# A change to a kernel

A Trainium2 kernel in raw Bass. Each change is traced through the code before it is run; then its result is given, and at the end why.

## The inputs

From the reference program:

~~~python
kernel_name = 'mk_vit_tower_cls_d1_tok_img768_r4_f1ec3d'
~~~

The reference program's inputs, by name, type and shape:

~~~text
x: float32 [64, 3, 96, 96]
cls_tok: float32 [1, 1, 192]
L0_tok_W: float32 [192, 768]
L0_tok_b: float32 [192]
L0_attn_qkv_w: float32 [576, 192]
L0_attn_qkv_b: float32 [576]
L0_attn_ln_g: float32 [192]
L0_attn_ln_b: float32 [192]
L0_ffn_f_know: float32 [128, 192, 128]
L0_ffn_r_know: float32 [128, 128, 192]
L0_ffn_W_fk: float32 [192, 64]
L0_ffn_b_fk: float32 [64]
L0_ffn_W_rk: float32 [192, 64]
L0_ffn_b_rk: float32 [64]
L0_ffn_emb_fk: float32 [128, 64]
L0_ffn_emb_rk: float32 [128, 64]
~~~

## The kernel

This version passes the check below. Parts that the changes do not touch are left out, as marked.

~~~python
import numpy as np
import concourse.bass as bass
from concourse import mybir
from contextlib import ExitStack
F32 = mybir.dt.float32
BF16 = mybir.dt.bfloat16
I32 = mybir.dt.int32
U32 = mybir.dt.uint32
ALU = mybir.AluOpType
ACT = mybir.ActivationFunctionType
AX = mybir.AxisListType
BATCH, CH, IMG, PATCH = 64, 3, 96, 16
HP = IMG // PATCH
TOK = HP * HP + 1
D = 192
DH = D // 2
HEADS, HD = 12, 16
HEADS_PER_QUAD = 4
QUADS = HEADS // HEADS_PER_QUAD
HALVES = 2
LN_EPS = 1e-5
BETA = 0.2
SCALE = HD ** -0.5
G_IMG = 8
GROUPS = BATCH // G_IMG
TILES = G_IMG // 2
SPAN = 64 + TOK
PAD = TOK + 2
SUB = G_IMG // 2 * CH * HP
LINE = PATCH * IMG
VG = 3
VGROUPS = HEADS // VG
VW = HD + 1
EXPERTS, RANK, DS, TOPK = 128, 128, 64, 4
TOKENS = BATCH * TOK
ROWS = 128
TTILES = -(-TOKENS // ROWS)
PTOK = TTILES * ROWS
LAST = TOKENS - (TTILES - 1) * ROWS
DONE = [TOKENS if g == GROUPS - 1 else (g + 1) * G_IMG * TOK for g in range(GROUPS)]
READY = [0] + [DONE[g] // ROWS for g in range(GROUPS - 1)] + [TTILES]
BATCHES = ((0, READY[4]), (READY[4], TTILES))
W = 64
SPREAD = max(hi - lo for lo, hi in BATCHES)
MAX_BLOCKS = (SPREAD * ROWS * TOPK + EXPERTS * (W - 1)) // W
SB = 2
RING = 4
BODY = SB * RING
OWNED = BODY * ROWS // W
STEPS = -(-MAX_BLOCKS // OWNED)
BLOCKS = STEPS * OWNED
SLOTS = BLOCKS * W
PHASES = ((0, 0), (0, 1), (1, 0), (1, 1))
DEPTH = (4, 2)
CHUNK = 16
def tiles_of(g):
    return list(range(READY[g - 1], READY[g])) if g >= 1 else []
def ring_order():
    uses = [("pixels", 0, u) for u in range(4)]
    uses += [("project", 0, n) for n in range(2)] + [("pixels", 1, u) for u in range(4)]
    for g in range(GROUPS + 1):
        if g + 1 < GROUPS:
            uses += [("project", g + 1, n) for n in range(2)]
        uses += [("turned", t, 0) for t in tiles_of(g)]
        if g + 2 < GROUPS:
            uses += [("pixels", g + 2, u) for u in range(4)]
        uses += [("logits", t, 0) for t in tiles_of(g)]
    return {use: n for n, use in enumerate(uses)}
ZEROED = (3, 3, 4, 4)
RING_USE = ring_order()
SLOTTED = {6: [0, 1, 2, 3], 7: [4, 5, 6, 7, 8]}
SCATTERED = {g: SLOTTED.get(g, []) for g in range(GROUPS - 1)}
def tower(nc, x, cls_tok, tok_w, tok_b, qkv_w, qkv_b, ln_g, ln_b,
          f_know, r_know, w_fk, b_fk, w_rk, b_rk, emb_fk, emb_rk, out):
    ctx = ExitStack()
    with ctx:
        phase = [ctx]
        def sb(name, shape, dt=F32):
            return phase[0].enter_context(nc.sbuf_tensor(name, shape, dt))
        def sem(name):
            return ctx.enter_context(nc.semaphore(name))
        bank = [ctx.enter_context(nc.psum_tensor(f"bank{i}", [128, 512], F32)) for i in range(8)]
        h2_dram = nc.dram_tensor("h2_dram", [PTOK, D], F32, kind="Internal").ap()
        wide_dram = [nc.dram_tensor(f"wide_dram{b}", [SLOTS, D], F32, kind="Internal").ap() for b in range(2)]
        mid_dram = [nc.dram_tensor(f"mid_dram{b}", [SLOTS, RANK], F32, kind="Internal").ap() for b in range(2)]
        ident = sb("ident", [128, 128])
        ones = sb("ones", [128, 128])
        before = sb("before", [128, 128], BF16)
        after = sb("after", [128, 128], BF16)
# ... lines 90 to 114 left out
        tmp_col = sb("tmp_col", [128, 1])
        phase[0] = ExitStack()
        tok_nat = sb("tok_nat", [DH, 2, CH * PATCH * PATCH])
        qkv_nat = sb("qkv_nat", [DH, 6, D])
# ... lines 119 to 124 left out
        emb_y = sb("emb_y", [128, 2])
        emb_t = sb("emb_t", [128, 2])
        emb_n1 = sb("emb_n1", [128, 2])
        emb_inv = sb("emb_inv", [128, 2])
        emb_nrm = sb("emb_nrm", [128, 2, DS])
        embT = sb("embT", [DS, 2, EXPERTS])
        wr_nat = sb("wr_nat", [DH, 2, 2, DS])
        wrT = sb("wrT", [DS, 2, D])
        br_col = sb("br_col", [DS, 2])
        phase[0].close()
        phase[0] = ctx
        x2b = sb("x2b", [ROWS, SPREAD, D])
        rank = [sb("rank0", [ROWS, BATCHES[0][1], 2 * EXPERTS])]
        phase[0] = ExitStack()
        rank.append(sb("rank1", [ROWS, SPREAD, 2 * EXPERTS]))
        phase[0].close()
        phase[0] = ExitStack()
        gat = [sb(f"gat{i}", [ROWS, TOPK, D]) for i in range(2)]
        acc = [sb(f"acc{i}", [ROWS, 2, D]) for i in range(2)]
        comb = [sb(f"comb{i}", [ROWS, RANK]) for i in range(2)]
        phase[0].close()
        phase[0] = ctx
        rank_room = sb("rank_room", [ROWS, SPREAD, 2 * EXPERTS])
        phase[0] = ExitStack()
        x2t = [sb(f"x2t{i}", [ROWS, D]) for i in range(3)]
        x2T = [sb(f"x2T{i}", [DH + 1, 2, ROWS]) for i in range(3)]
        logit = [sb(f"logit{i}", [ROWS, 2, EXPERTS]) for i in range(3)]
        escr = sb("escr", [ROWS, 2, EXPERTS])
        hot = [sb(f"hot{i}", [ROWS, 2, TOPK, EXPERTS], BF16) for i in range(3)]
        phase[0].close()
        phase[0] = ctx
        xs = [sb(f"xs{r}", [ROWS, SB, D]) for r in range(RING)]
        os_ = [sb(f"os{i}", [W, SB * ROWS // W, D]) for i in range(2)]
        xsT = [sb(f"xsT{i}", [128, SB * 256]) for i in range(2)]
        va = sb("va", [128, TILES + 3])
        rr = sb("rr", [128, TILES + 3])
        rt = sb("rt", [128, TILES + 3])
        top8 = [sb(f"top8_{i}", [ROWS, 2, 8]) for i in range(3)]
        idx8 = [sb(f"idx8_{i}", [ROWS, 2, 8], U32) for i in range(3)]
        nmax = [sb(f"nmax{i}", [ROWS, 2]) for i in range(3)]
        etop = sb("etop", [ROWS, 3, 2, TOPK])
        zsum = sb("zsum", [ROWS, 3, 2])
        s4 = sb("s4", [ROWS, 3, 2])
        den = sb("den", [ROWS, 3, 2])
        iden = sb("iden", [ROWS, 3, 2])
        pick = sb("pick", [ROWS, 2 * TOPK, EXPERTS])
        cnt_i = sb("cnt_i", [128, 2], I32)
        nblk_i = sb("nblk_i", [128, 2], I32)
# ... lines 173 to 175 left out
        diag = sb("diag", [128, 2, 128])
        base_b = sb("base_b", [128, 2 * EXPERTS])
        passed = sb("passed", [128, 2, BLOCKS], BF16)
        srank = sb("srank", [ROWS, 2 * EXPERTS])
        slotf = [sb(f"slotf{i}", [ROWS, 2 * TOPK]) for i in range(2)]
        phase[0] = ExitStack()
        lines = [sb(f"lines{s}", [SUB, LINE]) for s in range(2)]
        patches = [sb(f"patches{s}", [SUB, HALVES, HP, 128]) for s in range(2)]
# ... lines 184 to 186 left out
        ZW = 832
# ... lines 188 to 214 left out
        phase[0] = ExitStack()
        matrices = sb("matrices", [128, EXPERTS * 256])
        phase[0].close()
        phase[0] = ctx
# ... lines 219 to 236 left out
        queries_filled = sem("queries_filled")
# ... lines 238 to 259 left out
        cat_ready = sem("cat_ready")
        quad_ready = sem("quad_ready")
        v_filled = sem("v_filled")
        v_masked = sem("v_masked")
        scores_done = sem("scores_done")
# ... lines 265 to 280 left out
        logit_ready = sem("logit_ready")
        nmax_ready = sem("nmax_ready")
        exp_done = sem("exp_done")
        hot_ready = sem("hot_ready")
        rank_filled = sem("rank_filled")
        rank_copied = sem("rank_copied")
        hot_used = sem("hot_used")
        plan_ps = sem("plan_ps")
        plan_ev = [sem(f"plan_ev{b}") for b in range(2)]
        slot_ready = sem("slot_ready")
        scattered = [sem(f"scattered{t}") for t in range(BATCHES[0][1])] + [sem("scattered_rest")]
        f_loaded = sem("f_loaded")
        r_loaded = sem("r_loaded")
        xs_loaded = [[sem(f"xs_loaded{p}_{r}") for r in range(RING)] for p in range(4)]
        t_filled = [sem(f"t_filled{p}") for p in range(4)]
        t_copied = [sem(f"t_copied{p}") for p in range(4)]
        y_filled = [sem(f"y_filled{p}") for p in range(4)]
        y_copied = [sem(f"y_copied{p}") for p in range(4)]
        y_stored = [[sem(f"y_stored{p}_{r}") for r in range(RING)] for p in range(4)]
        experts_done = [sem(f"experts_done{p}") for p in range(4)]
        gathered = [[sem(f"gathered{p}_{i}") for i in range(2)] for p in range(2)]
        mid_ready = sem("mid_ready")
        mid_out = [sem(f"mid_out{i}") for i in range(2)]
        rows_ready = sem("rows_ready")
        rows_out = sem("rows_out")
        def take(engine):
            engine.sem_inc(taken, 1)
        block = ctx.enter_context(nc.Block())
        lines_view = x.rearrange("b c (hp r) w -> (b c hp) (r w)", r=PATCH)
        f_view = f_know.rearrange("n (p j) r -> p n (j r)", j=2)
        r_view = r_know.rearrange("n r d -> r n d")
        @block.sync
        def _(sp):
            sp.sem_inc(stored, 1)
            for p in range(4):
                for r in range(RING):
                    sp.sem_inc(y_stored[p][r], 1)
            sp.dma_start(lines[0][:], lines_view[0:SUB, :]).then_inc(lines_loaded[0], 16)
            sp.dma_start(lines[1][:], lines_view[SUB:2 * SUB, :]).then_inc(lines_loaded[1], 16)
# ... lines 320 to 325 left out
            for dst, src in (
# ... lines 327 to 334 left out
                    (br_col[:, 1:2], b_rk.rearrange("(p o) -> p o", o=1))):
                sp.dma_start(dst, src, allow_slow_non_contiguous=True).then_inc(w_loaded, 16)
            sp.wait_ge(consts, 1)
            sp.dma_start(h2_dram[TOKENS:PTOK, :], zeros[0:PTOK - TOKENS, 0:D]).then_inc(tail_zeroed, 16)
            def zero_slots(g):
                for i, dram, width, groups in ((0, wide_dram[0], D, range(0, 3)), (1, wide_dram[1], D, range(3, 6)),
                                               (2, mid_dram[0], RANK, range(0, 4)), (3, mid_dram[1], RANK, range(2, 6))):
                    if g in groups:
                        k = SLOTS * width // 128 // ZW // len(groups)
                        view = dram.rearrange("(p r) d -> p (r d)", p=128).rearrange("p (k z) -> p k z", z=ZW)
                        n = g - groups[0]
                        sp.dma_start(view[:, n * k:(n + 1) * k, :], zeros[:, None, :].to_broadcast([128, k, ZW]))\
                          .then_inc(zeroed[i], 16)
            def store_group(g):
                sp.wait_ge(h2_ready, TILES * (g + 1))
                for a in range(2):
                    rows = h2_dram[bass.ds(g * G_IMG * TOK, G_IMG * TOK), :]
                    view = rows.rearrange("(t a n) d -> n t a d", a=2, n=TOK)
                    sp.dma_start(view[:, :, a, :], h2[64 * a:64 * a + TOK]).then_inc(stored, 16)
            def load_lines(g1):
                for s in range(2):
                    sp.wait_ge(patches_ready, 2 * (g1 - 1) + s + 1)
                    row = g1 * (2 * SUB) + s * SUB
                    sp.dma_start(lines[s][:], lines_view[bass.ds(row, SUB), :]).then_inc(lines_loaded[s], 16)
            load_lines(1)
            load_lines(2)
            h2_tiles = h2_dram.rearrange("(t p) d -> p t d", p=ROWS)
            def reload(g):
                sp.wait_ge(stored, 32 * (g + 1) + 1)
                if g > 0:
                    sp.wait_ge(h2r_loaded, 16 * g)
                lo, hi = READY[g], READY[g + 1]
                sp.dma_start(h2r[:, lo:hi, :], h2_tiles[:, lo:hi, :]).then_inc(h2r_loaded, 16)
            sp.wait_ge(tail_zeroed, 16)
            def load_f(chunks):
                for n in chunks:
                    dst = matrices[0:DH, n * CHUNK * 256:(n + 1) * CHUNK * 256].rearrange("p (n k) -> p n k", k=256)
                    sp.dma_start(dst, f_view[:, n * CHUNK:(n + 1) * CHUNK, :]).then_inc(f_loaded, 16)
            for g in range(GROUPS):
                if g + 3 < GROUPS:
                    load_lines(g + 3)
                zero_slots(g)
                if g == GROUPS - 2:
                    sp.wait_ge(h_ready, 2 * GROUPS)
                    sp.wait_ge(ring_emptied, 2 + RING_USE["pixels", GROUPS - 1, 3] + 1)
                    load_f(range(0, 2))
                if g == GROUPS - 1:
                    for i in range(4):
                        sp.wait_ge(zeroed[i], 16 * ZEROED[i])
                    sp.wait_ge(scores_done, TILES * (GROUPS - 1))
                    sp.wait_ge(cat_ready, 2 * GROUPS)
                    sp.wait_ge(queries_filled, GROUPS)
                    sp.wait_ge(v_filled, 4 * GROUPS)
                    load_f(range(2, 4))
                store_group(g)
                reload(g)
            sp.wait_ge(res_used, GROUPS + 1)
            sp.wait_ge(stored, 32 * GROUPS + 1)
            load_f(range(4, EXPERTS // CHUNK))
            def expert_rows(ph):
                layer, b = PHASES[ph]
                src, width = ((wide_dram[b], D), (mid_dram[b], RANK))[layer]
                out_width = (RANK, D)[layer]
                used = sp.value_load(steps_used[0:1, b, layer:layer + 1], min_val=1, max_val=STEPS)
                def load(s, r):
                    rows = src[bass.ds((s * RING + r) * (SB * ROWS), SB * ROWS), :]
                    sp.dma_start(xs[r][:, :, 0:width], rows.rearrange("(k p) d -> p k d", p=ROWS))\
                      .then_inc(xs_loaded[ph][r], 16)
                for r in range(RING):
                    load(0, r)
                def store(s, r, copied):
                    sp.wait_ge(y_copied[ph], copied)
                    rows = wide_dram[b][bass.ds(s * (RING * SB * ROWS) + r * (SB * ROWS), SB * ROWS), 0:out_width]
                    sp.dma_start(rows.rearrange("(k p) d -> p k d", p=W), os_[r % 2][:, :, 0:out_width])\
                      .then_inc(y_stored[ph][r], 16)
                with sp.Fori(0, STEPS - 1) as s, sp.If(s + 1 < used):
                    for r in range(RING):
                        sp.wait_ge(t_filled[ph], s * RING + r + 1)
                        load(s + 1, r)
                        store(s, r, s * RING + (RING + r + 1))
                for r in range(RING):
                    store(used - 1, r, used * RING + (r + 1))
                for r in range(RING):
                    sp.wait_ge(y_stored[ph][r], used * 16 + 1)
                sp.sem_inc(experts_done[ph], 1)
            sp.wait_ge(plan_ev[0], 4)
            for t in range(*BATCHES[0]):
                sp.wait_ge(scattered[t], 64)
            sp.wait_ge(plan_ev[1], 4)
            expert_rows(0)
            sp.wait_ge(scattered[-1], 64 * (BATCHES[1][1] - BATCHES[1][0]))
            expert_rows(1)
            for n in range(0, EXPERTS, CHUNK):
                dst = matrices[:, n * D:(n + CHUNK) * D].rearrange("p (n k) -> p n k", k=D)
                sp.dma_start(dst, r_view[:, n:n + CHUNK, :]).then_inc(r_loaded, 16)
            for b in range(2):
                for i in range(2):
                    sp.wait_ge(mid_out[i], 64 * len(range(i, BATCHES[b][1], 2)))
                expert_rows(2 + b)
            for t in range(TTILES):
                n = ROWS if t < TTILES - 1 else LAST
                sp.wait_ge(rows_ready, t + 1)
                sp.dma_start(out[t * ROWS:t * ROWS + n, :], h2r[0:n, t, :]).then_inc(rows_out, 16)
            sp.wait_ge(rows_out, 16 * TTILES)
        @block.gpsimd
        def _(pool):
            step = [0]
            def link(ins):
                step[0] += 1
                ins.then_inc(pool_step, 1)
                pool.wait_ge(pool_step, step[0])
            pool.memset(zeros[:], 0.0).then_inc(consts, 1)
            link(pool.memset(ident[:], 0.0))
            link(pool.affine_select(out=ident[:], in_=ident[:], compare_op=ALU.not_equal, fill=1.0,
                                    base=0, pattern=[[-1, 128]], channel_multiplier=1))
            link(pool.iota(part_i[:], pattern=[[0, 1]], base=0, channel_multiplier=1))
            pool.memset(ones[:], 1.0).then_inc(consts, 1)
            def head_masks():
                link(pool.memset(head_mask[:], 1.0))
                link(pool.affine_select(out=head_mask[:], in_=head_mask[:], compare_op=ALU.is_ge, fill=0.0,
                                        base=0, pattern=[[-TOK, VG], [0, VW]], channel_multiplier=1))
                pool.affine_select(out=head_mask[:], in_=head_mask[:], compare_op=ALU.is_ge, fill=0.0,
                                   base=TOK - 1, pattern=[[TOK, VG], [0, VW]], channel_multiplier=-1)\
                    .then_inc(consts, 1)
# ... lines 459 to 473 left out
            def regroup(g1, s):
                pool.wait_ge(lines_loaded[s], 16 * (g1 + 1))
                take(pool)
                if not (isinstance(g1, int) and g1 == 0):
                    pool.wait_ge(ring_filled, RING_USE["pixels", g1 - 1, 2 * s + 1] + 1)
                    take(pool)
                for half in range(HALVES):
                    w = LINE // HALVES
                    src = lines[s][:, half * w:(half + 1) * w].rearrange("q (r w c) -> q w r c", r=8, c=PATCH)
                    dst = patches[s][:, half].rearrange("q w (r c) -> q w r c", c=PATCH)
                    last = pool.tensor_copy(dst, src)
                last.then_inc(patches_ready, 1)
            def sums(g, k):
# ... lines 487 to 497 left out
                else:
                    pool.wait_ge(cat_ready, 2 * g + 1)
                pool.tensor_tensor(qk_sum[64:128], half[:, :, 0:TOK], half[:, :, 2:PAD], ALU.add).then_inc(sums_ready, 1)
                pool.wait_ge(sums_ready, 2 * g + k + 1)
                pool.tensor_tensor(half[:, :, 1:1 + TOK], half[:, :, 1:1 + TOK], qk_sum[64:128], ALU.add)\
                    .then_inc(cat_ready, 1)
                if k == 1:
                    pool.wait_ge(cat_ready, 2 * g + 2)
            def residual(g):
                pool.wait_ge(h_ready, 2 * (g + 1))
                pool.wait_ge(res_used, g + 1)
                pool.tensor_tensor(h_res[:], h[:], v_bias[:, None, :].to_broadcast([SPAN, TILES, D]),
                                   ALU.add).then_inc(res_ready, 1)
            def group(g, more):
                if more > 0:
                    sums(g + 1, 0)
                    sums(g + 1, 1)
                    residual(g + 1)
                if more > 2:
                    for s in range(2):
                        regroup(g + 3, s)
# ... lines 519 to 530 left out
            def scatter_x2(b, t):
                if t == BATCHES[b][0]:
                    pool.wait_ge(zeroed[b], 16 * 3)
                pool.wait_ge(slot_ready, t + 1)
                if b == 1:
                    pool.wait_ge(xb_ready, t - BATCHES[1][0] + 1)
                take(pool)
                for e in range(TOPK):
                    pool.indirect_dma_start(wide_dram[b], bass.IndirectOffsetOnAxis(ap=slots[:, t, e:e + 1], axis=0),
                                            x2b[:, t - BATCHES[b][0], :], None)\
                        .then_inc(scattered[min(t, BATCHES[0][1])], 16)
            for g in range(GROUPS - 1):
                group(g, min(3, GROUPS - 1 - g))
                for t in SCATTERED[g]:
                    scatter_x2(0, t)
            def gather(layer, b, t):
                i = t % 2
                for e in range(TOPK):
                    k = layer * TOPK + e
                    pool.indirect_dma_start(gat[i][:, e, :], None, wide_dram[b],
                                            bass.IndirectOffsetOnAxis(ap=slots[:, t, k:k + 1], axis=0))\
                        .then_inc(gathered[layer][i], 16)
            def scatter_mid(b, t):
                pool.wait_ge(mid_ready, t + 1)
                take(pool)
                for e in range(TOPK):
                    pool.indirect_dma_start(mid_dram[b],
                                            bass.IndirectOffsetOnAxis(ap=slots[:, t, TOPK + e:TOPK + e + 1], axis=0),
                                            comb[t % 2][:], None).then_inc(mid_out[t % 2], 16)
# ... lines 560 to 583 left out
        def _(pe):
# ... lines 585 to 587 left out
            def filled(ins):
                fills[0] += 1
                ins.then_inc(setup_ps, 1)
            def room():
                if fills[0] >= 4:
                    pe.wait_ge(setup_ev, fills[0] - 3)
                return fill_banks[fills[0]]
            def token_weights():
                for kt in range(CH * HALVES):
                    b = room()
                    for c in range(2):
                        last = pe.transpose(b[:, c * DH:(c + 1) * DH], tok_nat[:, c, kt * 128:(kt + 1) * 128],
                                            ident[0:DH, 0:DH])
                    filled(last)
            def projection_weights():
                for c in range(6):
                    b = room()
                    for j in range(2):
                        last = pe.transpose(b[0:DH, j * DH:(j + 1) * DH], qkv_nat[:, c, j * DH:(j + 1) * DH],
                                            ident[0:DH, 0:DH])
                    filled(last)
            def router_weights():
                b = room()
                for r in range(2):
                    for j in range(2):
                        last = pe.transpose(b[0:DS, (2 * r + j) * DH:(2 * r + j + 1) * DH], wr_nat[:, r, j, :],
                                            ident[0:DH, 0:DH])
                filled(last)
# ... lines 616 to 646 left out
            def to_pixels(g1, s):
                pe.wait_ge(patches_ready, 2 * g1 + s + 1)
                for half in range(HALVES):
                    u = RING_USE["pixels", g1, 2 * s + half]
                    pe.wait_ge(ring_emptied, u + 1)
                    cols = bank[u % 2][:, 0:HP * SUB].rearrange("p (k b c y v) -> p k v b c y", k=CH, b=4, c=CH, y=HP)
                    for w in range(HP):
                        last = pe.transpose(cols[:, w % CH, w // CH], patches[s][:, half, w, :], ident[0:SUB, 0:SUB])
                    last.then_inc(ring_filled, 1)
# ... lines 656 to 672 left out
            def turn_xn(g):
                for j in range(TILES):
                    f, t = divmod(j, 2)
                    pe.wait_ge(xn_ready, TILES * g + j + 1)
                    if t == 0 and not (isinstance(g, int) and g == 0):
                        pe.wait_ge(v_masked, 4 * g - 1 + f)
                    for k in range(2):
                        last = pe.transpose(bank[2 + 3 * f][0:DH, k * 256 + t * 128:k * 256 + t * 128 + SPAN],
                                            xn[:, j, k * DH:(k + 1) * DH], ident[0:SPAN, 0:SPAN])
                    if t == 1:
                        last.then_inc(xn_transposed, 1)
            def project(g, n):
# ... lines 685 to 693 left out
                for j in range(2):
                    last = pe.matmul(dst[:, 0:G_IMG * TOK], w_qkT[:, j, cols],
                                     xnT[:, j].rearrange("p i n -> p (i n)"), start=j == 0, stop=j == 1)
                last.then_inc(ring_filled if n < 2 else queries_filled, 1)
            def project_values(g, embedding):
                pe.wait_ge(rep_ready, g + 1)
                for m in range(G_IMG):
# ... lines 701 to 711 left out
                    if t == 1:
                        last.then_inc(v_filled, 1)
            def scores(g, j):
                if j == 0:
                    pe.wait_ge(quad_ready, g + 1)
                    pe.wait_ge(cat_ready, 2 * g + 2)
                pe.wait_ge(scores_read, TILES * g + j + 1)
                b = bank[4 + 2 * (j % 2)]
# ... lines 720 to 726 left out
            def turn(g, j):
                pe.wait_ge(probs_ready, TILES * g + j + 1)
                pe.wait_ge(pT_copied, TILES * g + j + 1)
                for v in range(VGROUPS):
                    last = pe.transpose(bank[7][0:VG * TOK, v * SPAN:(v + 1) * SPAN],
                                        probs[:, j % 2, VG * v:VG * (v + 1), :].rearrange("p a b -> p (a b)"),
                                        ident[0:SPAN, 0:SPAN])
                last.then_inc(p_transposed, 1)
# ... lines 735 to 749 left out
            def route_transpose(t):
                u = RING_USE["turned", t, 0]
                pe.wait_ge(x2t_ready, t + 1)
                pe.wait_ge(ring_emptied, u + 1)
                src = x2b[:, t, :] if t < BATCHES[0][1] else x2t[t % 3][:]
                for j in range(2):
                    last = pe.transpose(bank[u % 2][0:DH, j * ROWS:(j + 1) * ROWS], src[:, j * DH:(j + 1) * DH], ident[:])
                last.then_inc(ring_filled, 1)
            def route_logits(t):
                u = RING_USE["logits", t, 0]
                pe.wait_ge(x2T_copied, t + 1)
                pe.wait_ge(ring_emptied, u + 1)
                pe.wait_ge(one_row, 1)
                pe.matmul(bank[u % 2][:, 0:256], x2T[t % 3][:, 0, :], r_mat[:, 0, :], start=True, stop=False)
                pe.matmul(bank[u % 2][:, 0:256], x2T[t % 3][0:DH, 1, :], r_mat[0:DH, 1, :], start=False, stop=True)\
                  .then_inc(ring_filled, 1)
            def ranks(t, mat, done):
                first = t in (BATCHES[0][0], BATCHES[1][0])
                for e in range(TOPK):
                    last = pe.matmul(bank[3][:, 0:256], mat[:], hot[t % 3][:, :, e, :],
                                     start=first and mat is before and e == 0, stop=False, skip_group_check=True)
                last.then_inc(done, 1)
            def ranks_before(t):
                pe.wait_ge(hot_ready, t + 1)
                if t == BATCHES[1][0]:
                    pe.wait_ge(plan_ev[0], 4)
                ranks(t, before, rank_filled)
            def ranks_after(t):
                pe.wait_ge(rank_copied, t + 1)
                ranks(t, after, hot_used)
# ... lines 780 to 891 left out
            def experts(ph):
                layer, b = PHASES[ph]
                parts = (2, 1)[layer]
                kp = (DH, RANK)[layer]
                width = (RANK, D)[layer]
                used = pe.value_load(steps_used[0:1, b, layer:layer + 1], min_val=1, max_val=STEPS)
                def transposed(s, r):
                    pe.wait_ge(xs_loaded[ph][r], 16 * (s + 1))
                    pe.wait_ge(t_copied[ph], s * RING + r + 1)
                    for k in range(SB):
                        for j in range(parts):
                            src = xs[r][:, k, j:D:2] if layer == 0 else xs[r][:, k, 0:RANK]
                            c = k * 256 + j * ROWS
                            last = pe.transpose(bank[r % 2][0:kp, c:c + ROWS], src, ident[:])
                    last.then_inc(t_filled[ph], 1)
                def products(s, r, starts):
                    pe.wait_ge(t_copied[ph], s * RING + r + 3)
                    pe.wait_ge(y_copied[ph], s * RING + (RING + r + 1 - DEPTH[layer]))
                    for k in range(SB):
                        for half in range(2):
                            out_bank, n = (bank[2 + r], 2 * k + half) if layer == 0 else (bank[2 + 2 * (r % 2) + k], half)
                            for j in range(parts):
                                c = k * 256 + j * ROWS + half * W
                                last = pe.matmul(
                                    out_bank[0:W, n * width:(n + 1) * width], xsT[r % 2][0:kp, c:c + W],
                                    matrices[0:kp, bass.ds(starts[(r * SB + k) * 2 + half] + j * ROWS, width)],
                                    start=j == 0, stop=j == parts - 1)
                    last.then_inc(y_filled[ph], 1)
                transposed(0, 0)
                with pe.Fori(0, STEPS) as s, pe.If(s < used):
                    _, starts = nc.values_load_multi_w_load_instructions(
                        owner[0:1, b, layer, bass.ds(s * OWNED, OWNED)], engines=[mybir.EngineType.PE],
                        min_val=0, max_val=(EXPERTS - 1) * (256, D)[layer],
                        skip_runtime_bounds_check_because="owner is clamped to the experts where it is computed")
                    for r in range(RING):
                        if r + 1 < RING:
                            transposed(s, r + 1)
                        else:
                            with pe.If(s + 1 < used):
                                transposed(s + 1, 0)
                        products(s, r, starts)
            for ph in range(4):
                if ph == 0:
                    pe.wait_ge(plan_ev[1], 4)
                    pe.wait_ge(f_loaded, 16 * (EXPERTS // CHUNK))
                if ph == 2:
                    pe.wait_ge(r_loaded, 16 * (EXPERTS // CHUNK))
                experts(ph)
        @block.scalar
        def _(act):
            act.sem_inc(ring_emptied, 2)
            act.sem_inc(pT_copied, 1)
            for p in range(4):
                act.sem_inc(t_copied[p], 2)
                act.sem_inc(y_copied[p], RING)
            act.wait_ge(consts, 1)
            for a, n, w in ((pixT[:].rearrange("p a b c d -> p (a b c) d"), HALVES * CH * G_IMG, 64),
                            (qk_pad[0][:], 2 * QUADS * G_IMG, PAD), (qk_pad[1][:], 2 * QUADS * G_IMG, PAD)):
                act.activation(a, zeros[:, None, 0:w].to_broadcast([128, n, w]), ACT.Copy)\
                   .then_inc(cleared, 1)
            act.wait_ge(cleared, 3)
            def pixels(g1):
                for u in range(4):
                    s, half = divmod(u, 2)
                    n = RING_USE["pixels", g1, u]
                    act.wait_ge(ring_filled, n + 1)
                    if u == 0 and not (isinstance(g1, int) and g1 == 0):
                        act.wait_ge(patch_done, 2 * g1)
                    src = bank[n % 2][:, 0:HP * SUB].rearrange("p (k b n) -> p k b n", k=CH, b=4)
                    dst = pixT[:, half, :, s * 4:(s + 1) * 4, 1:TOK]
                    act.activation(dst, src, ACT.Copy).then_inc(ring_emptied, 1)
            def copy_xnT(g):
                for f in range(2):
                    act.wait_ge(xn_transposed, 2 * g + f + 1)
                    src = bank[2 + 3 * f][0:DH, :].rearrange("p (k a n) -> p k a n", k=2, a=4)[:, :, :, 0:TOK]
                    act.activation(xnT[:, :, 4 * f:4 * f + 4, :], src, ACT.Copy).then_inc(xnT_copied, 1)
            def replicate(g):
                act.wait_ge(xnT_copied, 2 * (g + 1))
                act.activation(xnT_rep[:], xnT[:].rearrange("p k (i o) n -> p (k i) o n", o=1)
                               .to_broadcast([DH, 2 * G_IMG, VG, TOK]), ACT.Copy).then_inc(rep_ready, 1)
            def pad(g, m, copies=(0, 1)):
                n = RING_USE["project", g, (5 - m) // 2]
# ... lines 974 to 987 left out
            def quads(g):
                act.wait_ge(cat_ready, 2 * g + 1)
                for hh in range(HEADS_PER_QUAD):
                    last = act.activation(k_quad[:, :, hh, :], qk_pad[g % 2][:, QUADS * G_IMG:, 1:1 + TOK],
                                          ACT.Copy, scale=head_rows[:, hh:hh + 1])
                last.then_inc(quad_ready, 1)
            def exps(g, j):
                act.wait_ge(scores_read, TILES * g + j + 3)
                p = probs[:, j % 2].rearrange("p a b -> p (a b)")
                act.activation(p, p, ACT.Exp).then_inc(probs_ready, 1)
            def copy_pT(g, j):
                act.wait_ge(p_transposed, TILES * g + j + 3)
                act.activation(probsT[:, j % 2].rearrange("p a b -> p (a b)"), bank[7][0:VG * TOK, 0:VGROUPS * SPAN],
                               ACT.Copy).then_inc(pT_copied, 1)
            def route_x2(t):
                act.wait_ge(nb2_ready, READY.index(max(r for r in READY if r <= t)) + 1)
                if t < BATCHES[0][1]:
                    dst = x2b[:, t, :]
                else:
                    dst = x2t[t % 3][:]
                    if t >= BATCHES[0][1] + 3:
                        act.wait_ge(x2T_copied, t - 2)
                act.activation(dst, h2r[:, t, :], ACT.Identity, bias=nb2[:, t:t + 1], scale=rs2[:, t:t + 1])\
                   .then_inc(x2t_ready, 1)
            def route_T(t):
                u = RING_USE["turned", t, 0]
                act.wait_ge(ring_filled, u + 1)
                act.activation(x2T[t % 3][0:DH].rearrange("p j n -> p (j n)"), bank[u % 2][0:DH, 0:2 * ROWS], ACT.Copy)\
                   .then_inc(ring_emptied, 1)
                act.wait_ge(ring_emptied, u + 3)
                act.sem_inc(x2T_copied, 1)
            def route_logit(t):
                u = RING_USE["logits", t, 0]
                act.wait_ge(ring_filled, u + 1)
                if t >= 3:
                    act.wait_ge(top_ready, 2 * t - 4)
                act.activation(logit[t % 3][:].rearrange("p r n -> p (r n)"), bank[u % 2][:, 0:256], ACT.Copy)\
                   .then_inc(ring_emptied, 1)
                act.wait_ge(ring_emptied, u + 3)
                act.sem_inc(logit_ready, 1)
            def route_exp(t):
                i = t % 3
                act.wait_ge(nmax_ready, t + 1)
                if t in READY[1:]:
                    act.wait_ge(wt_step, 4 * READY.index(t))
                for r in range(2):
                    act.activation(escr[:, r, :], logit[i][:, r, :], ACT.Exp, bias=nmax[i][:, r:r + 1],
                                   accum_out=zsum[:, i, r:r + 1])
                    last = act.activation(etop[:, i, r, :], top8[i][:, r, 0:TOPK], ACT.Exp,
                                          bias=nmax[i][:, r:r + 1])
                last.then_inc(exp_done, 1)
                act.wait_ge(exp_done, t + 1)
            def route_rank(t):
                b = int(t >= BATCHES[1][0])
                act.wait_ge(rank_filled, t + 1)
                act.activation(rank[b][:, t - BATCHES[b][0], :], bank[3][:, 0:256], ACT.Copy).then_inc(rank_copied, 1)
            def attention(g):
                more = GROUPS - 1 - g
# ... lines 1046 to 1105 left out
            for t in end_tiles:
                route_exp(t)
                route_rank(t)
            lo, hi = BATCHES[1]
            for t in range(lo, hi):
                if t - lo < BATCHES[0][1]:
                    act.wait_ge(scattered[t - lo], 64)
                act.activation(x2b[:, t - lo, :], h2r[:, t, :], ACT.Identity,
                               bias=nb2[:, t:t + 1], scale=rs2[:, t:t + 1]).then_inc(xb_ready, 1)
            def experts(ph):
                layer, b = PHASES[ph]
                parts = (2, 1)[layer]
                kp = (DH, RANK)[layer]
                width = (RANK, D)[layer]
                used = act.value_load(steps_used[0:1, b, layer:layer + 1], min_val=1, max_val=STEPS)
                def results(s, r):
                    act.wait_ge(y_filled[ph], s * RING + r + 1)
                    if r < 2:
                        act.wait_ge(y_stored[ph][r + 2], 16 * s + 1)
                    else:
                        act.wait_ge(y_stored[ph][r - 2], 16 * s + 17)
                    if layer == 0:
                        last = act.activation(os_[r % 2][:, :, 0:width],
                                              bank[2 + r][0:W, :].rearrange("p (n w) -> p n w", w=width), ACT.Copy)
                    else:
                        for k in range(SB):
                            src = bank[2 + 2 * (r % 2) + k][0:W, 0:2 * width].rearrange("p (n w) -> p n w", w=width)
                            last = act.activation(os_[r % 2][:, 2 * k:2 * k + 2, :], src, ACT.Copy)
                    last.then_inc(y_copied[ph], 1)
                with act.Fori(0, STEPS) as s, act.If(s < used):
                    for r in range(RING):
                        act.wait_ge(t_filled[ph], s * RING + r + 1)
                        src = bank[r % 2][0:kp, :].rearrange("p (k c) -> p k c", k=SB)[:, :, 0:parts * ROWS]
                        dst = xsT[r % 2][0:kp, :].rearrange("p (k c) -> p k c", k=SB)[:, :, 0:parts * ROWS]
                        act.activation(dst, src, ACT.Copy).then_inc(t_copied[ph], 1)
                        if r > 0:
                            results(s, r - 1)
                    results(s, RING - 1)
            act.wait_ge(plan_ev[1], 4)
            for ph in range(4):
                experts(ph)
        @block.vector
        def _(dve):
            step = [0]
            def link(ins):
                step[0] += 1
                ins.then_inc(dve_step, 1)
                dve.wait_ge(dve_step, step[0])
# ... lines 1154 to 1156 left out
            def root_guess(y, a, steps):
                dve.tensor_scalar(y.bitcast(I32), a.bitcast(I32), -0.5, float(0x5f3759df), ALU.mult, ALU.add)\
                   .then_inc(steps, 1)
            def root_newton(y, a, t, steps, n, i):
                dve.wait_ge(steps, n + 3 * i + 1)
                dve.tensor_tensor(t, y, y, ALU.mult).then_inc(steps, 1)
                dve.wait_ge(steps, n + 3 * i + 2)
                dve.scalar_tensor_tensor(t, t, -0.5, a, ALU.mult, ALU.mult).then_inc(steps, 1)
                dve.wait_ge(steps, n + 3 * i + 3)
                dve.scalar_tensor_tensor(y, t, 1.5, y, ALU.add, ALU.mult).then_inc(steps, 1)
            ROOT = 10
            def inverse_root(y, a, t, steps, n):
                root_guess(y, a, steps)
                for i in range(3):
                    root_newton(y, a, t, steps, n, i)
                dve.wait_ge(steps, n + ROOT)
# ... lines 1173 to 1184 left out
            def got():
                fills[0] += 1
                dve.wait_ge(setup_ps, fills[0])
                return fill_banks[fills[0] - 1]
# ... lines 1189 to 1193 left out
            def projections():
                for c in range(6):
                    b = got()
                    for j in range(2):
                        dst = w_qkT[:, j, c * DH:(c + 1) * DH] if c < 4 else w_vT[:, j, (c - 4) * DH:(c - 3) * DH]
                        last = dve.tensor_copy(dst, b[0:DH, j * DH:(j + 1) * DH])
                    last.then_inc(setup_ev, 1)
# ... lines 1201 to 1223 left out
            def embeddings():
                link(dve.tensor_tensor(emb_sq[:], emb[:], emb[:], ALU.mult))
                link(dve.tensor_reduce(emb_n2[:], emb_sq[:], axis=AX.X, op=ALU.add))
                link(dve.tensor_scalar(emb_a[:], emb_n2[:], 1e-30, None, ALU.max))
                inverse_root(emb_y[:], emb_a[:], emb_t[:], emb_y_step, 0)
                link(dve.tensor_tensor(emb_n1[:], emb_n2[:], emb_y[:], ALU.mult))
                link(dve.tensor_scalar(emb_n1[:], emb_n1[:], 1e-8, None, ALU.add))
                link(dve.reciprocal(emb_inv[:], emb_n1[:]))
                dve.tensor_tensor(emb_nrm[:], emb[:], emb_inv[:, :, None].to_broadcast([128, 2, DS]), ALU.mult)\
                   .then_inc(embn_ready, 1)
            def ones_columns():
                dve.wait_ge(consts, 3)
                for m in range(G_IMG):
                    dve.tensor_copy(vals[:, m, :, :, HD:VW],
                                    head_mask[:, None, :, HD:VW].to_broadcast([VG * TOK, VGROUPS, VG, 1]))
                for i in range(3):
                    last = dve.memset(x2T[i][DH:DH + 1, 0, :], 1.0)
                last.then_inc(one_row, 1)
            def router(part):
                b = got()
                if part == 0:
                    dve.tensor_copy(embT[:].rearrange("p r d -> p (r d)"), b[0:DS, 0:256]).then_inc(setup_ev, 1)
                elif part == 1:
                    dve.tensor_copy(r_mat[0:DH].rearrange("p j n -> p (j n)"), b[0:DH, 0:512]).then_inc(setup_ev, 1)
                else:
                    dve.tensor_copy(r_mat[DH:DH + 1, 0, :], b[DH:DH + 1, 0:256]).then_inc(setup_ev, 1)
# ... lines 1250 to 1285 left out
            def newton(columns):
                c0, c1, _ = columns
                y, a, t = rr[:, c0:c1], va[:, c0:c1], rt[:, c0:c1]
                link(dve.tensor_tensor(t, y, y, ALU.mult))
                link(dve.scalar_tensor_tensor(t, t, -0.5, a, ALU.mult, ALU.mult))
                link(dve.scalar_tensor_tensor(y, t, 1.5, y, ALU.add, ALU.mult))
            def keep_factors(columns):
                _, c1, ts = columns
                if ts:
                    lo, hi = ts[0], ts[-1] + 1
                    dve.tensor_copy(rs2[:, lo:hi], rr[:, TILES:c1])
                    dve.scalar_tensor_tensor(nb2[:, lo:hi], mv2[:, lo:hi, 0], -1.0, rr[:, TILES:c1], ALU.mult, ALU.mult)\
                       .then_inc(nb2_ready, 1)
            def normalise(g1):
                for j in range(TILES):
                    if j == 0 and not (isinstance(g1, int) and g1 == 0):
                        dve.wait_ge(xn_transposed, 2 * g1)
                    dve.tensor_scalar(xn[:, j, :], h[:, j, :], mv[:, j, 0:1], rr[0:SPAN, j:j + 1],
                                      ALU.subtract, ALU.mult).then_inc(xn_ready, 1)
            def values(g, f):
                mask = head_mask[:, None, :, 0:HD].to_broadcast([VG * TOK, 2 * VGROUPS, VG, HD])
                dve.wait_ge(v_filled, 4 * g + f + 1)
                src = bank[2 + 3 * (f % 2)][0:VG * TOK, 0:2 * D]
                dve.tensor_tensor(vals[:, 2 * f:2 * f + 2].rearrange("p m a b c -> p (m a) b c")[:, :, :, 0:HD],
                                  src.rearrange("p (a b c) -> p a b c", b=VG, c=HD), mask, ALU.mult)\
                   .then_inc(v_masked, 1)
            def softmax_in(g, j):
                b = bank[4 + 2 * (j % 2)]
                dve.wait_ge(scores_done, TILES * g + j + 1)
                s = b[0:SPAN, 0:HEADS * TOK].rearrange("p (a b) -> p a b", b=TOK)
                dve.tensor_reduce(smax[:, j % 2, :], s, axis=AX.X, op=ALU.max).then_inc(smax_ready, 1)
                dve.wait_ge(smax_ready, TILES * g + j + 1)
                dve.wait_ge(p_transposed, TILES * g + j + 1)
                dve.tensor_tensor(probs[:, j % 2], s, smax[:, j % 2, :, None].to_broadcast([SPAN, HEADS, TOK]),
                                  ALU.subtract).then_inc(scores_read, 1)
# ... lines 1321 to 1336 left out
            def queries(g):
                dve.wait_ge(queries_filled, g + 1)
                for m in range(2):
                    src = bank[7][64 * m:64 * m + 64, 0:G_IMG * TOK].rearrange("p (i n) -> p i n", n=TOK)
                    for c in range(2):
                        half = slice(64 * c, 64 * c + 64)
                        last = dve.tensor_scalar(qk_pad[g % 2][half, m * G_IMG:(m + 1) * G_IMG, 1:1 + TOK], src,
                                                 qk_scale[half, 0:1], qk_bias[half, m:m + 1], ALU.mult, ALU.add)
                last.then_inc(queries_padded, 1)
# ... lines 1346 to 1379 left out
                def slot_part():
                    if parts and not planned:
                        slot(0, *parts.pop(0))
# ... lines 1383 to 1468 left out
            def plan(b, part):
                if part == 0:
                    dve.wait_ge(hot_used, BATCHES[b][1])
                    cnt = bank[3][:, 0:256].rearrange("p (r n) -> p r n", r=2)
                    link(dve.tensor_tensor(diag[:], cnt, ident[:, None, :].to_broadcast([128, 2, 128]), ALU.mult))
# ... lines 1474 to 1502 left out
            def slot(b, t, part):
                i = t % 2
                if part == 0:
                    dve.tensor_tensor(srank[:], rank[b][:, t - BATCHES[b][0], :], base_b[:], ALU.add).then_inc(slot_step, 1)
                    dve.wait_ge(slot_step, 2 * t + 1)
                for e in range(part * TOPK, (part + 1) * TOPK):
# ... lines 1509 to 1568 left out
_INS = ['x', 'cls_tok', 'L0_tok_W', 'L0_tok_b', 'L0_attn_qkv_w', 'L0_attn_qkv_b', 'L0_attn_ln_g', 'L0_attn_ln_b',
        'L0_ffn_f_know', 'L0_ffn_r_know', 'L0_ffn_W_fk', 'L0_ffn_b_fk', 'L0_ffn_W_rk', 'L0_ffn_b_rk',
        'L0_ffn_emb_fk', 'L0_ffn_emb_rk']
def kernel(**inputs):
# ... lines 1573 to 1576 left out
    for name in _INS:
        a = np.ascontiguousarray(inputs[name])
        arrays[f"in_{name}"] = a
        args.append(nc.dram_tensor(f"in_{name}", a.shape, mybir.dt.from_np(a.dtype), kind="ExternalInput").ap())
    res = nc.dram_tensor("out_0", (TOKENS, D), F32, kind="ExternalOutput").ap()
# ... lines 1582 to 1585 left out
~~~

## The check

Each version is built for the chip and then run in the instruction-level simulator with its race detector on. The run must end, and the outputs must be finite and agree with the reference within bounds. A version can fail by a data race, a semaphore race, a deadlock, NaN or inf, wrong values, a read of memory that it has not written, or a refusal by the build. The simulator fills memory that was never written with NaN and refuses most reads of bytes that still belong to an earlier tile. The race detector takes semaphore waits and drains, with what follows from them, as order. Queue order serves between TensorE's matmuls and transposes, except in the row-tile case below; on another engine it does not order a compute instruction's write after an earlier compute instruction's read, whatever the distance. It also counts as data races, when nothing orders them, two engines on one PSUM bank and 32-partition quadrant, reads included; two matmuls from different row tiles of one tiling mode into one bank and quadrant; and two Pool instructions in which different Q7 cores both read or both write the same 16 partitions, the cores being counted from each operand's start partition. A wait on an engine's compute instruction covers its earlier compute instructions. Most reads of SBUF or PSUM bytes last written under another tensor's name are refused, padding included.

## Change 1, to the kernel above

~~~diff
--- before.py
+++ after.py
@@ -52,6 +52,7 @@
 SLOTS = BLOCKS * W
 PHASES = ((0, 0), (0, 1), (1, 0), (1, 1))
 DEPTH = (4, 2)
+WARM = (12, 20, 12, 12)
 CHUNK = 16
 def tiles_of(g):
     return list(range(READY[g - 1], READY[g])) if g >= 1 else []
@@ -134,7 +135,15 @@
         phase[0].close()
         phase[0] = ctx
         x2b = sb("x2b", [ROWS, SPREAD, D])
-        rank = [sb("rank0", [ROWS, BATCHES[0][1], 2 * EXPERTS])]
+        rank = []
+        phase[0] = ExitStack()
+        rank.append(sb("rank0", [ROWS, BATCHES[0][1], 2 * EXPERTS]))
+        phase[0].close()
+        phase[0] = ExitStack()
+        os_late = [sb(f"os{i}", [W, SB * ROWS // W, D]) for i in (2, 3)]
+        phase[0].close()
+        phase[0] = ctx
+        rank0_room = sb("rank0_room", [ROWS, BATCHES[0][1], 2 * EXPERTS])
         phase[0] = ExitStack()
         rank.append(sb("rank1", [ROWS, SPREAD, 2 * EXPERTS]))
         phase[0].close()
@@ -154,7 +163,7 @@
         phase[0].close()
         phase[0] = ctx
         xs = [sb(f"xs{r}", [ROWS, SB, D]) for r in range(RING)]
-        os_ = [sb(f"os{i}", [W, SB * ROWS // W, D]) for i in range(2)]
+        os_ = [sb(f"os{i}", [W, SB * ROWS // W, D]) for i in range(2)] + os_late
         xsT = [sb(f"xsT{i}", [128, SB * 256]) for i in range(2)]
         va = sb("va", [128, TILES + 3])
         rr = sb("rr", [128, TILES + 3])
@@ -290,6 +299,7 @@
         slot_ready = sem("slot_ready")
         scattered = [sem(f"scattered{t}") for t in range(BATCHES[0][1])] + [sem("scattered_rest")]
         f_loaded = sem("f_loaded")
+        r_first = sem("r_first")
         r_loaded = sem("r_loaded")
         xs_loaded = [[sem(f"xs_loaded{p}_{r}") for r in range(RING)] for p in range(4)]
         t_filled = [sem(f"t_filled{p}") for p in range(4)]
@@ -382,19 +392,15 @@
                     for i in range(4):
                         sp.wait_ge(zeroed[i], 16 * ZEROED[i])
                     sp.wait_ge(scores_done, TILES * (GROUPS - 1))
-                    sp.wait_ge(cat_ready, 2 * GROUPS)
-                    sp.wait_ge(queries_filled, GROUPS)
-                    sp.wait_ge(v_filled, 4 * GROUPS)
-                    load_f(range(2, 4))
+                    load_f(range(2, 3))
                 store_group(g)
                 reload(g)
             sp.wait_ge(res_used, GROUPS + 1)
             sp.wait_ge(stored, 32 * GROUPS + 1)
-            load_f(range(4, EXPERTS // CHUNK))
+            load_f(range(3, EXPERTS // CHUNK))
             def expert_rows(ph):
                 layer, b = PHASES[ph]
                 src, width = ((wide_dram[b], D), (mid_dram[b], RANK))[layer]
-                out_width = (RANK, D)[layer]
                 used = sp.value_load(steps_used[0:1, b, layer:layer + 1], min_val=1, max_val=STEPS)
                 def load(s, r):
                     rows = src[bass.ds((s * RING + r) * (SB * ROWS), SB * ROWS), :]
@@ -402,18 +408,10 @@
                       .then_inc(xs_loaded[ph][r], 16)
                 for r in range(RING):
                     load(0, r)
-                def store(s, r, copied):
-                    sp.wait_ge(y_copied[ph], copied)
-                    rows = wide_dram[b][bass.ds(s * (RING * SB * ROWS) + r * (SB * ROWS), SB * ROWS), 0:out_width]
-                    sp.dma_start(rows.rearrange("(k p) d -> p k d", p=W), os_[r % 2][:, :, 0:out_width])\
-                      .then_inc(y_stored[ph][r], 16)
                 with sp.Fori(0, STEPS - 1) as s, sp.If(s + 1 < used):
                     for r in range(RING):
                         sp.wait_ge(t_filled[ph], s * RING + r + 1)
                         load(s + 1, r)
-                        store(s, r, s * RING + (RING + r + 1))
-                for r in range(RING):
-                    store(used - 1, r, used * RING + (r + 1))
                 for r in range(RING):
                     sp.wait_ge(y_stored[ph][r], used * 16 + 1)
                 sp.sem_inc(experts_done[ph], 1)
@@ -426,7 +424,7 @@
             expert_rows(1)
             for n in range(0, EXPERTS, CHUNK):
                 dst = matrices[:, n * D:(n + CHUNK) * D].rearrange("p (n k) -> p n k", k=D)
-                sp.dma_start(dst, r_view[:, n:n + CHUNK, :]).then_inc(r_loaded, 16)
+                sp.dma_start(dst, r_view[:, n:n + CHUNK, :]).then_inc(r_first if n < 6 * CHUNK else r_loaded, 16)
             for b in range(2):
                 for i in range(2):
                     sp.wait_ge(mid_out[i], 64 * len(range(i, BATCHES[b][1], 2)))
@@ -917,6 +915,8 @@
                                     matrices[0:kp, bass.ds(starts[(r * SB + k) * 2 + half] + j * ROWS, width)],
                                     start=j == 0, stop=j == parts - 1)
                     last.then_inc(y_filled[ph], 1)
+                for n in range(WARM[ph]):
+                    pe.matmul(bank[7][:, 0:ROWS], ident[:], ones[:], start=True, stop=True)
                 transposed(0, 0)
                 with pe.Fori(0, STEPS) as s, pe.If(s < used):
                     _, starts = nc.values_load_multi_w_load_instructions(
@@ -935,7 +935,10 @@
                     pe.wait_ge(plan_ev[1], 4)
                     pe.wait_ge(f_loaded, 16 * (EXPERTS // CHUNK))
                 if ph == 2:
-                    pe.wait_ge(r_loaded, 16 * (EXPERTS // CHUNK))
+                    pe.wait_ge(r_first, 16 * 6)
+                    for n in range(WARM[0]):
+                        pe.matmul(bank[7][:, 0:ROWS], ident[:], ones[:], start=True, stop=True)
+                    pe.wait_ge(r_loaded, 16 * (EXPERTS // CHUNK - 6))
                 experts(ph)
         @block.scalar
         def _(act):
@@ -1120,18 +1123,19 @@
                 used = act.value_load(steps_used[0:1, b, layer:layer + 1], min_val=1, max_val=STEPS)
                 def results(s, r):
                     act.wait_ge(y_filled[ph], s * RING + r + 1)
-                    if r < 2:
-                        act.wait_ge(y_stored[ph][r + 2], 16 * s + 1)
-                    else:
-                        act.wait_ge(y_stored[ph][r - 2], 16 * s + 17)
+                    act.wait_ge(y_stored[ph][r], 16 * s + 1)
                     if layer == 0:
-                        last = act.activation(os_[r % 2][:, :, 0:width],
+                        last = act.activation(os_[r][:, :, 0:width],
                                               bank[2 + r][0:W, :].rearrange("p (n w) -> p n w", w=width), ACT.Copy)
                     else:
                         for k in range(SB):
                             src = bank[2 + 2 * (r % 2) + k][0:W, 0:2 * width].rearrange("p (n w) -> p n w", w=width)
-                            last = act.activation(os_[r % 2][:, 2 * k:2 * k + 2, :], src, ACT.Copy)
+                            last = act.activation(os_[r][:, 2 * k:2 * k + 2, :], src, ACT.Copy)
                     last.then_inc(y_copied[ph], 1)
+                    act.wait_ge(y_copied[ph], s * RING + (RING + r + 1))
+                    rows = wide_dram[b][bass.ds(s * (RING * SB * ROWS) + r * (SB * ROWS), SB * ROWS), 0:width]
+                    act.dma_start(rows.rearrange("(k p) d -> p k d", p=W), os_[r][:, :, 0:width])\
+                       .then_inc(y_stored[ph][r], 16)
                 with act.Fori(0, STEPS) as s, act.If(s < used):
                     for r in range(RING):
                         act.wait_ge(t_filled[ph], s * RING + r + 1)
~~~

### Trace

1. The hunks, in order.
   - `WARM = (12, 20, 12, 12)`: a constant, one entry per phase.
   - `rank0` goes into a scope that closes. `os2` and `os3` are laid on the same bytes, and `rank0_room` reserves the range.
   - `os_` grows from two buffers to four.
   - A new semaphore `r_first`.
   - SP at g = 7: the waits on `cat_ready`, `queries_filled` and `v_filled` go, and chunk 3 of `matrices` moves to the later load.
   - SP's `store` is removed. `r_view` loads are split over `r_first` and `r_loaded`.
   - PE: dummy matmuls into `bank[7]`, and the split wait before phase 2.
   - ACT: `results` waits on `y_stored[ph][r]`, uses `os_[r]`, waits on its own `y_copied` and issues the store.

2. Constants. TOK = 37 and TOKENS = 2368, so TTILES = 19 and READY = 0, 2, 4, 6, 9, 11, 13, 16, 19. BATCHES = (0, 9), (9, 19) and SPREAD = 10. MAX_BLOCKS = (5120 + 8064)/64 = 206, OWNED = 16, STEPS = 13, BLOCKS = 208.

3. Layout. `rank0` holds 9·256·4 = 9216 bytes per partition. Each `os` buffer holds 4·192·4 = 3072 bytes, so `os2` and `os3` take 6144 bytes from the same base. `rank0_room` is 9216 bytes, as `rank0` was, so later addresses do not move and nothing grows. `rank1` starts above `rank0_room`, so it does not meet the late buffers.

4. Can ACT write `os_[2]` while `rank0` is still read? The printed reader is `slot(0, t, 0)`, which adds `rank[b]` into `srank`. Before `experts`, ACT runs t = 9..18 with `act.wait_ge(scattered[t - lo], 64)` for t - lo = 0..8. Pool issues those scatters only after `pool.wait_ge(slot_ready, t + 1)`, and slots of tile t need its `srank`. The first late write is also behind `plan_ev[1]`. All nine reads are therefore covered. The earlier ACT writes of `rank0` precede those reads through `rank_copied`, which PE awaits before it raises `hot_used`, and through DVE's wait on `hot_used` in `plan`.

5. Names. The store reads `os_[r][:, :, 0:width]` on 64 partitions. Layer 0 writes exactly width 128 for four n. Layer 1 writes n = 0, 1, then 2, 3, all 192 columns. No byte under the name `rank0` is read through `os2` or `os3`.

6. Semaphore counts in the store path. `y_copied` starts at 4. For s = 0, r = 0 the activation brings it to 5, and the wait asks 0 + 4 + 0 + 1 = 5. For s = 5, r = 2 the wait asks 27, and 4 + 23 results gives 27. For s = 12, r = 3 both are 56. The DMA is thus behind the completed activation, and in layer 1 behind both, since the wait covers the earlier one.

7. Reuse of `os_[r]`. `y_stored[ph][r]` starts at 1 by SP. At s = 0 the wait asks 1. At s = 1 it asks 17, the store of step 0. At s = 12 it asks 193. ACT always waits for the earlier store before issuing another on that semaphore, so one DMA per semaphore is in flight, and the full 16 means landed, as the Trainium skill's DMA page states. SP's +1 is ordered before the first DMA by the wait for 1. No semaphore race follows.

8. Across phases: the last stores of phase 0 are not awaited by ACT, so can phase 1 overwrite `os_[3]` under them? Phase 1's first result needs `y_filled[1]`, hence `xs_loaded[1]`. SP issues that load only after `y_stored[0][r] >= used * 16 + 1` for all r. The reuse is ordered through SP and PE.

9. DRAM rows in layer 0. Store (s, r) overwrites columns 0..127 of rows that load (s, r) read. The load completes before `xs_loaded`, transpose, `t_filled`, `xsT` copy, product and `y_filled`, all before the ACT store. Load (s+1, r) touches rows 1024 further on. No overlap is unordered.

10. DRAM rows in layer 1. The stores overwrite `wide_dram[b]`, which Pool's layer 0 gathers read. SP waits for `mid_out[i]` before `expert_rows(2 + b)`: for b = 0, 64·5 and 64·4. Those scatters follow the combine that consumes the gathers. ACT inherits this through `xs_loaded` and `y_filled`. `experts_done` still follows every store, since `used` stores per r give 16·used + 1.

11. Could SP run ahead now that `store` is gone? Load (s+1, r) waits for `t_filled[ph] >= 4s + r + 1`, the transpose that read `xs[r]`. That suffices for the buffer. Its only other tie was the store, which now hangs on ACT.

12. Deadlock. PE's layer 0 product (s, r) asks `y_copied >= 4s + r + 1`, in layer 1 `4s + r + 3`, against a start of 4. ACT raises it without waiting on SP beyond the loads. ACT's wait for 16s + 1 needs only its own issued DMA. No cycle appears.

13. Legality of the store. ACT may issue HWDGE copies, and the two issuers SP and ACT match the pair that the DMA page names. Shapes: 256 rows as (4, 64) against `[64, 4, width]`. `s` comes from ACT's own loop, and `width` is defined there.

14. `r_first`: n = 0, 16, .., 80 are six chunks giving 96, and n = 96, 112 give 32 on `r_loaded`. The waits ask 16·6 and 16·2. Both are complete totals.

15. Dummy matmuls. `bank[7][:, 0:128]`, with `ident` and `ones` both fp32 [128, 128], is a legal 512-byte output. Is another engine on bank 7? Expert transposes use banks 0 and 1, products banks 2 to 5. The printed earlier users are `copy_pT` on ACT and `queries` on DVE. PE's wait on `rank_copied` up to 19 covers ACT's earlier reads, and `plan_ev[1] >= 4` covers DVE's. Whether `plan` reads bank 7 after its fourth event is left out. PE's own writes stay in queue order on one row tile. `ones` was set by Pool's second `consts` increment, before DVE's `consts >= 3` and `one_row`, which PE awaits.

16. Chunk 2 at g = 7. It covers bytes 32768 to 49151 of `matrices` on partitions 0..95. Remaining waits: `zeroed`, `scores_done >= 28`, and from g = 6 `h_ready >= 16` and the ring. The removed ones guard group 7's sums and projections. Do their operands lie in chunk 2 or in chunk 3? The printed start holds lines 12288 and patches 12288 bytes; lines 184 to 214 are left out, so the rest cannot be placed. `pixT` (12288), a zeros tile (3328) and `qk_pad[0]` (7488) would suit the kept waits if they fill chunk 2. This stays unproven.

17. Chunk 3 now waits for `stored >= 257`, thus for `h2_ready` of all groups, which follows attention's last reads of projections and sums. It loses no protection.

18. Weighing. The store path, the aliasing and the counts all close. The riskiest new access is the chunk 2 DMA with three waits fewer; only `scores_done`, `h_ready` and `zeroed` stand before it, and no printed line contradicts them. If it failed, it would be a data race. The `os2` write over `rank0` is closed by `act.wait_ge(scattered[t - lo], 64)`. The forecast is a pass.

Verdict before the run: it passes the check (chance of passing: 81 in 100).

### Result

The version passed the check. It also gave the right result on a Trainium2 chip.

## Why change 1 passed

A near version failed with a semaphore race:

~~~text
SemaphoreRace: PE (I-4612) waits for semaphore $188 r_loaded >= 96, which can be met by SP (I-378) (incremented it to 16), SP (I-379) (incremented it to 32), SP (I-380) (incremented it to 48), SP (I-381) (incremented it to 64), SP (I-382) (incremented it to 80), SP (I-383) (incremented it to 96) and also by SP (I-380) (incremented it to 48), SP (I-381) (incremented it to 64), SP (I-382) (incremented it to 80), SP (I-383) (incremented it to 96), SP (I-384) (incremented it to 112), SP (I-385) (incremented it to 128): on hardware the wait may pass after either.
~~~

From that version to this one:

~~~diff
--- before.py
+++ after.py
@@ -300,4 +300,5 @@
         scattered = [sem(f"scattered{t}") for t in range(BATCHES[0][1])] + [sem("scattered_rest")]
         f_loaded = sem("f_loaded")
+        r_first = sem("r_first")
         r_loaded = sem("r_loaded")
         xs_loaded = [[sem(f"xs_loaded{p}_{r}") for r in range(RING)] for p in range(4)]
@@ -424,5 +425,5 @@
             for n in range(0, EXPERTS, CHUNK):
                 dst = matrices[:, n * D:(n + CHUNK) * D].rearrange("p (n k) -> p n k", k=D)
-                sp.dma_start(dst, r_view[:, n:n + CHUNK, :]).then_inc(r_loaded, 16)
+                sp.dma_start(dst, r_view[:, n:n + CHUNK, :]).then_inc(r_first if n < 6 * CHUNK else r_loaded, 16)
             for b in range(2):
                 for i in range(2):
@@ -935,8 +936,8 @@
                     pe.wait_ge(f_loaded, 16 * (EXPERTS // CHUNK))
                 if ph == 2:
-                    pe.wait_ge(r_loaded, 16 * (EXPERTS // CHUNK - 2))
+                    pe.wait_ge(r_first, 16 * 6)
                     for n in range(WARM[0]):
                         pe.matmul(bank[7][:, 0:ROWS], ident[:], ones[:], start=True, stop=True)
-                    pe.wait_ge(r_loaded, 16 * (EXPERTS // CHUNK))
+                    pe.wait_ge(r_loaded, 16 * (EXPERTS // CHUNK - 6))
                 experts(ph)
         @block.scalar
~~~

The easiest place to break is PE's early start before phase 2. PE now waits until six of the eight `r_view` chunks are in, runs 12 dummy matmuls, then waits for the rest. Eight loads raise 128 in all.

The near version used `r_loaded` for both waits: first `16 * (EXPERTS // CHUNK - 2)` = 96, then 128. The message lists two sets that can meet 96: SP I-378 to I-383, or a set with I-384 and I-385 in it. SP issues all eight loads without waiting between them, so 96 did not say which increments had arrived. The rule is in the message, and the Trainium skill's DMA page agrees: DMAs in flight on one semaphore can fill each other's count.

Here `r_first if n < 6 * CHUNK else r_loaded` gives n = 0 to 80 their own semaphore. `pe.wait_ge(r_first, 16 * 6)` asks for 96 of 96, and `pe.wait_ge(r_loaded, 16 * (EXPERTS // CHUNK - 6))` for 32 of 32. Each wait needs every increment of its semaphore, so only one set can meet it.

The store move holds the same way. `act.wait_ge(y_stored[ph][r], 16 * s + 1)` keeps one store in flight per semaphore, and `act.wait_ge(y_copied[ph], s * RING + (RING + r + 1))` puts each store after its copy.

The trace in hindsight. The forecast was right. Step 14 decided it: 96 on `r_first` and 32 on `r_loaded` are full totals. It did not name the hazard of a partial count, and step 18 ranked the chunk 2 load as riskiest instead.

Step 18 is false in "only `scores_done`, `h_ready` and `zeroed` stand before it": SP has also passed the `ring_emptied` wait at g = 6, and `store_group(6)` and `reload(6)` with `h2_ready` >= 28 and `stored` >= 225.

Step 16 rested on left-out allocations and a guessed layout. The pass settles that doubt for the simulator, and that no race on bank 7 arose from the left-out `plan`. Steps 4 and 10 leaned partly on unseen `slot` and `combine` lines.

To carry over. When a wait for a group of DMAs is split to start early, check that the early wait asks for the full total of its semaphore, or that the later DMAs' increments are ordered after the wait or after the increments that it counts; otherwise give the early ones their own semaphore.
